# A change to a kernel

A Trainium2 kernel in Tile for eight cores. Each change is traced through the code before it is run; then its result is given, and at the end why.

## The reference

~~~python
import numpy as np
import jax
import jax.numpy as jnp
def _softmax(x, axis=-1):
    return jax.nn.softmax(x, axis=axis)
def _gelu(x):
    return jax.nn.gelu(x, approximate=True)
def _silu(x):
    return jax.nn.silu(x)
def _sigmoid(x):
    return jax.nn.sigmoid(x)
def _layernorm(x, axis=-1, eps=1e-05):
    m = jnp.mean(x, axis=axis, keepdims=True)
    v = jnp.var(x, axis=axis, keepdims=True)
    return (x - m) / jnp.sqrt(v + eps)
def _scatter_add(tgt, idx, src, axis=0):
    return tgt.at[idx].add(src)
def _segment_sum(src, seg, n):
    return jax.ops.segment_sum(src, seg, n)
kernel_name = 'mk_adj_resnorm_d2_adj_r2_a623fd'
def setup_float32(seed: int=0):
    np.random.seed(seed)
    _w = jnp.asarray
    def _rec_inputs():
        import jax
        import jax.numpy as jnp
        _gk = jax.random.key(0)
        x = -0.000929 + 1 * jax.random.normal(jax.random.fold_in(_gk, 1), (8192, 64), jnp.float32)
        _a = jax.random.bernoulli(jax.random.fold_in(_gk, 2), 0.000488281, (8192, 8192))
        _a = jnp.logical_or(_a, jnp.swapaxes(_a, -1, -2))
        _a = jnp.logical_or(_a, jnp.eye(8192, dtype=bool))
        _af = _a.astype(jnp.float32)
        adj = _af
        return (x, adj)
    x, adj = _rec_inputs()
    def _L0_gnn_setup():
        import jax, jax.numpy as jnp
        import numpy as np
        N, D_IN, D_OUT = (8192, 64, 64)
        AVG_DEG = 32.0
        L2_EPS = 1e-12
        key = jax.random.key(0)
        kx, ka, kw, kb = jax.random.split(key, 4)
        X = jax.random.normal(kx, (N, D_IN), dtype=jnp.float32)
        adj = (jax.random.uniform(ka, (N, N)) < AVG_DEG / N).astype(jnp.float32)
        bound = 1.0 / np.sqrt(2 * D_IN)
        W = jax.random.uniform(kw, (2 * D_IN, D_OUT), dtype=jnp.float32, minval=-bound, maxval=bound)
        b = jax.random.uniform(kb, (D_OUT,), dtype=jnp.float32, minval=-bound, maxval=bound)
        return {'X': X, 'adj': adj, 'W': W, 'b': b}
    _L0_gnn_all = _L0_gnn_setup()
    _L0_gnn_in = {k: v for k, v in _L0_gnn_all.items() if k in ('W', 'b')}
    del _L0_gnn_all
    def _L1_gnn_setup():
        import jax, jax.numpy as jnp
        import numpy as np
        N = 8192
        F = 64
        O = 64
        key = jax.random.key(0)
        k1, k2, k3 = jax.random.split(key, 3)
        features = jax.random.normal(k1, (N, F), dtype=jnp.float32)
        adj = jax.random.uniform(k2, (N, N), dtype=jnp.float32)
        W = jax.random.normal(k3, (O, 2 * F), dtype=jnp.float32)
        return {'features': features, 'adj': adj, 'W': W}
    _L1_gnn_all = _L1_gnn_setup()
    _L1_gnn_in = {k: v for k, v in _L1_gnn_all.items() if k in ('W',)}
    del _L1_gnn_all
    return {'x': x, 'adj': adj, 'L0_gnn_W': _L0_gnn_in['W'], 'L0_gnn_b': _L0_gnn_in['b'], 'L1_gnn_W': _L1_gnn_in['W']}
def reference_float32(x, adj, L0_gnn_W, L0_gnn_b, L1_gnn_W):
    import jax
    import jax.numpy as jnp
    def _L0_gnn_ref(X, adj, W, b):
        import jax, jax.numpy as jnp
        import numpy as np
        N, D_IN, D_OUT = (8192, 64, 64)
        AVG_DEG = 32.0
        L2_EPS = 1e-12
        deg = jnp.clip(jnp.sum(adj, axis=1, keepdims=True) + 1.0, 1.0, None)
        h_neigh = (adj @ X + X) / deg
        concat = jnp.concatenate([X, h_neigh], axis=1)
        z = concat @ W + b
        out = jax.nn.relu(z)
        norm = jnp.linalg.norm(out, axis=1, keepdims=True)
        return out / jnp.maximum(norm, L2_EPS)
    def _L1_gnn_ref(features, adj, W):
        import jax, jax.numpy as jnp
        import numpy as np
        N = 8192
        F = 64
        O = 64
        deg = jnp.sum(adj, axis=1, keepdims=True)
        neigh = adj @ features / (deg + 1.0)
        data = jnp.concatenate([features, neigh], axis=-1)
        return data @ W.T
    x = _layernorm(x + _L0_gnn_ref(x, adj, L0_gnn_W, L0_gnn_b), axis=-1)
    x = _layernorm(x + _L1_gnn_ref(x, adj, L1_gnn_W), axis=-1)
    return x
_drawn_inputs = setup_float32
def setup_float32(seed=0):
    import zlib
    import numpy as np
    out = dict(_drawn_inputs(seed))
    spreads = {}
    factors = {'L0_gnn_b': 2.874}
    for name, (base, spread) in spreads.items():
        noise = np.random.default_rng([zlib.crc32(name.encode()), seed]).standard_normal(out[name].shape)
        drawn = base * np.exp(spread * noise) if base else spread * noise
        out[name] = jnp.asarray(drawn.astype(out[name].dtype))
    for name, factor in factors.items():
        out[name] = (out[name] * factor).astype(out[name].dtype)
    return out
def setup_inputs():
    return {k: jnp.asarray(v).astype(jnp.bfloat16) for k, v in setup_float32(0).items()}
def reference(**inputs):
    out = reference_float32(**{k: v.astype(jnp.float32) for k, v in inputs.items()})
    return jax.tree.map(lambda v: v.astype(jnp.bfloat16), out)
~~~

## The kernel

This version passes the check below.

~~~python
from concourse import mybir, masks
import concourse.bass as bass
from concourse.libnrt import PhysicalAddress, get_dma_mask_from_physical, logical_to_physical_core_id
def input_shard_spec():
    return {"adj": (("core_a", "core_b", "hbm"), None), "x": (("core_a", "core_b", "hbm"), None)}
def kernel(tc, ins, outs):
    nc = tc.nc
    bf, f32 = mybir.dt.bfloat16, mybir.dt.float32
    OP = mybir.AluOpType
    AF = mybir.ActivationFunctionType
    x, adj, W0, b0, W1 = (ins[k] for k in ("x", "adj", "L0_gnn_W", "L0_gnn_b", "L1_gnn_W"))
    out = outs[0]
    GROUPS = [list(range(8))]
    NB = 32
    adj_r = adj[:, :].rearrange("(hr g i l) (a c) -> hr l g a i c", hr=2, g=4, i=32, l=4, a=4)
    adj_v = adj[:, :].rearrange("(hr gp g i l) (a s h c) -> hr l h gp a i g s c", hr=2, gp=2, g=2, i=32, l=4, a=4, s=2, h=2)
    x_v = x[:, :].rearrange("(h p l) f -> p h (l f)", h=2, p=128)
    out_v = out[:, :].rearrange("(c h p l) f -> h p c (l f)", c=8, h=2, p=128)
    ENG = {mybir.EngineType.DVE, mybir.EngineType.PE, mybir.EngineType.Activation, mybir.EngineType.Pool, mybir.EngineType.SP}
    with (
        tc.tile_pool(name="const", bufs=1) as cp,
        tc.tile_pool(name="ld", bufs=5) as lp,
        tc.tile_pool(name="adjT", bufs=1) as ap_,
        tc.tile_pool(name="work", bufs=3) as wp,
        tc.tile_pool(name="pset", bufs=1, space=bass.MemoryType.PSUM) as pset,
        tc.tile_pool(name="pacc", bufs=2, space=bass.MemoryType.PSUM) as pacc,
        tc.tile_pool(name="pm", bufs=2, space=bass.MemoryType.PSUM) as pm,
    ):
        xo = cp.tile([128, 8, 64], bf, name="xo")
        w0s = cp.tile([64, 2, 64], bf, name="w0s")
        w1r = cp.tile([64, 128], bf, name="w1r")
        bias = cp.tile([128, 64], bf, name="bias")
        nc.sync.dma_start(out=xo[:].rearrange("p (h l) f -> p h (l f)", h=2), in_=x_v)
        nc.scalar.dma_start(out=w0s[:], in_=W0[:, :].rearrange("(t k) n -> k t n", t=2))
        eps = cp.tile([128, 1], f32, name="eps")
        warm = cp.tile([128, 1], f32, name="warm")
        nc.vector.memset(eps[:], 1e-5)
        nc.scalar.activation(out=warm[:], in_=eps[:], func=AF.Sqrt)
        nc.scalar.dma_start(out=bias[:], in_=b0[None, :].to_broadcast([128, 64]))
        nc.scalar.dma_start(out=w1r[:], in_=W1[:, :])
        yall = [cp.tile([128, 8, 64], bf, name=f"ya{k}") for k in range(8)]
        xw = cp.tile([128, 8, 8, 65], bf, name="xw")
        og = [cp.tile([128, 8, 256], bf, name=f"og{h}") for h in range(2)]
        xwo = cp.tile([128, 8, 65], bf, name="xwo")
        z0 = cp.tile([128, 8, 64], f32, name="z0")
        d2 = cp.tile([128, 8], f32, name="d2")
        e2 = cp.tile([128, 8], f32, name="e2")
        identb = cp.tile([128, 128], bf, name="identb")
        identf = cp.tile([128, 128], f32, name="identf")
        zero = cp.tile([128, 128], bf, name="zero")
        w1c = cp.tile([64, 2, 64], f32, name="w1c")
        ob = [cp.tile([128, 4, 64], bf, name=f"ob{h}") for h in range(2)]
        ms_cm = tc.manual_schedule(engines=ENG)
        ms_cm.__enter__()
        masks.make_identity(nc, identb[:])
        masks.make_identity(nc, identf[:])
        cc_cm = tc.collective(replica_groups=GROUPS, shared_outs=[y[:] for y in yall] + [xw[:], og[0][:], og[1][:]], sems=11)
        cc = cc_cm.__enter__()
        nc.gpsimd.memset(xwo[:, :, 64:65], 1.0)
        nc.vector.memset(zero[:], 0.0)
        xto_p = pset.tile([64, 8, 128], bf, name="xto_p", tag="s0")
        xto = cp.tile([64, 8, 128], bf, name="xto")
        for k in range(8):
            nc.tensor.transpose(out=xto_p[:, k, :], in_=xo[:, k, :], identity=identb[:])
        nc.scalar.copy(out=xto[:, 0:4, :], in_=xto_p[:, 0:4, :])
        nc.vector.tensor_copy(out=xto[:, 4:8, :], in_=xto_p[:, 4:8, :])
        zo_p = [pset.tile([128, 8, 64], f32, name=f"zo_p{t}", tag=f"s{1 + t}") for t in range(2)]
        for t in range(2):
            for k in range(8):
                nc.tensor.matmul(out=zo_p[t][:, k, :], lhsT=xto[:, k, :], rhs=w0s[:, 1 - t, :], start=True, stop=True)
        nc.scalar.copy(out=xwo[:, 0:4, 0:64], in_=zo_p[0][:, 0:4, :])
        nc.vector.tensor_copy(out=xwo[:, 4:8, 0:64], in_=zo_p[0][:, 4:8, :])
        inc = cc.remote_dma_broadcast_einops(
            xw[:].rearrange("p e k f -> p (e k f)"), xwo[:].rearrange("p k f -> p (k f)"), remote_sem=cc.sems[8],
            repeat="R (m e) f -> S (R m) (e f)", sizes={"e": 8},
        )
        cc.wait_inc(cc.sems[8], inc, acquire=[xw[:]])
        def setup2():
            nc.vector.tensor_tensor(
                out=z0[:], in0=zo_p[1][:], in1=bias[:].unsqueeze(1).to_broadcast([128, 8, 64]), op=OP.add
            )
            wcen = cp.tile([64, 2, 64], f32, name="wcen")
            st, mv = cp.tile([64, 2, 6], f32, name="wst"), cp.tile([64, 2, 2], f32, name="wmv")
            w1p = pm.tile([64, 2, 64], f32, name="w1p", tag="m")
            nc.vector.tensor_copy(out=wcen[:, 0, :], in_=w1r[:, 64:128])
            nc.vector.tensor_tensor(out=wcen[:, 1, :], in0=w1r[:, 0:64], in1=identf[0:64, 0:64], op=OP.add)
            for t in range(2):
                nc.vector.bn_stats(out=st[:, t, :], in_=wcen[:, t, :])
            for t in range(2):
                nc.vector.bn_aggr(out=mv[:, t, :], in_=st[:, t, :])
            for t in range(2):
                nc.vector.tensor_scalar(out=wcen[:, t, :], in0=wcen[:, t, :], scalar1=mv[:, t, 0:1], scalar2=None, op0=OP.subtract)
            for t in range(2):
                nc.tensor.transpose(out=w1p[:, t, :], in_=wcen[:, t, :], identity=identf[0:64, 0:64])
            nc.scalar.copy(out=w1c[:], in_=w1p[:])
            for j in range(4):
                acc2.append(pset.tile([128, 512], f32, name=f"acc2{j}", tag=f"s{j}"))
                nc.tensor.matmul(out=acc2[j][:, 0:128], lhsT=zero[:], rhs=zero[:], start=True, stop=False, skip_group_check=True)
        acc2 = []
        def a2(rb):
            return acc2[rb // 2][:, 64 * (rb % 2):64 * (rb % 2) + 64]
        adjT = [ap_.tile([128, NB, 128], f32, name=f"aT{k}") for k in range(8)]
        aTb = [
            t[:].rearrange("p t i -> p (t i)").bitcast(bf).rearrange("p (t i two) -> p t i two", t=NB, two=2) for t in adjT
        ]
        st8 = [dict() for _ in range(8)]
        def wt(rb, name, shape, dt=f32):
            st8[rb][name] = wp.tile(shape, dt, name=name)
            return st8[rb][name]
        def load_t(rb, j):
            A = lp.tile([128, 2, 2, 256], f32, name="A")
            if rb < 7 or j < 2:
                nc.sync.dma_start(out=A[:].rearrange("p g s c -> p (g s c)").bitcast(bf), in_=adj_r[rb // 4, rb % 4, j])
            else:
                for g in range(2):
                    for c in range(2):
                        nc.sync.dma_start(out=A[:, g, c].bitcast(bf), in_=adj_v[rb // 4, rb % 4, j - 2, 1][:, :, g, c])
            st8[rb][j] = A
        def tr(rb, j, half):
            A = st8[rb][j]
            if rb < 7 or j < 2:
                nc.vector.transpose(
                    out=adjT[rb][:, 16 * half:16 * half + 16, 32 * j:32 * j + 32].rearrange("p t (s m) -> p t s m", s=2),
                    in_=A[:].rearrange("p s h (m t) -> h p t s m", t=16)[half],
                )
            else:
                t0 = 16 * (j - 2) + 8 * half
                nc.vector.transpose(
                    out=adjT[rb][:, t0:t0 + 8, 64:128].rearrange("p t (g i) -> p t g i", g=2),
                    in_=A[:].rearrange("p g s (m t) -> p t g (s m)", t=16)[:, 8 * half:8 * half + 8],
                )
        def cols(rb, k, e):
            return aTb[rb][:, 16 * (k // 4) + 2 * e + k % 4 // 2, :, k % 2]
        def l1(rb, h, lo=0, hi=8):
            if (h, lo) == (0, 0):
                st8[rb]["acc"] = pacc.tile([128, 65], f32, name="acc")
                nc.tensor.matmul(out=st8[rb]["acc"][:], lhsT=identb[:], rhs=xwo[:, rb, :], start=True, stop=False)
            acc = st8[rb]["acc"]
            for e in range(lo, hi):
                for k in range(4 * h, 4 * h + 4):
                    nc.tensor.matmul(
                        out=acc[:], lhsT=cols(rb, k, e), rhs=xw[:, e, k, :], start=False, stop=(k == 7 and e == 7)
                    )
        def ln_a0(rb):
            d1 = wt(rb, "d1", [128, 1])
            nc.vector.tensor_scalar(out=d1[:], in0=st8[rb]["acc"][:, 64:65], scalar1=1.0, scalar2=None, op0=OP.max)
        def ln_a(rb, fast):
            acc, d1 = st8[rb]["acc"], st8[rb]["d1"]
            z, zr = wt(rb, "z", [128, 64]), wt(rb, "zr", [128, 64])
            sq, ss, rn = wt(rb, "sq", [128, 64]), wt(rb, "ss", [128, 1]), wt(rb, "rn", [128, 1])
            nc.vector.scalar_tensor_tensor(out=z[:], in0=z0[:, rb, :], scalar=d1[:], in1=acc[:, 0:64], op0=OP.mult, op1=OP.add)
            nc.scalar.activation(out=zr[:], in_=z[:], func=AF.Relu)
            if fast:
                nc.vector.scalar_tensor_tensor(out=sq[:], in0=z[:], scalar=0.0, in1=z[:], op0=OP.max, op1=OP.mult, accum_out=ss[:])
            else:
                nc.scalar.activation(out=sq[:], in_=zr[:], func=AF.Square, accum_out=ss[:])
            nc.scalar.activation(out=rn[:], in_=ss[:], func=AF.Sqrt)
            nc.scalar.copy(out=d2[:, rb:rb + 1], in_=acc[:, 64:65])
            nc.gpsimd.tensor_scalar(out=e2[:, rb:rb + 1], in0=d2[:, rb:rb + 1], scalar1=d2[:, rb:rb + 1], scalar2=1e-5, op0=OP.mult, op1=OP.mult)
        def ln_n(rb):
            n = wt(rb, "n", [128, 1])
            nc.vector.scalar_tensor_tensor(
                out=n[:], in0=st8[rb]["d1"][:], scalar=1e-12, in1=st8[rb]["rn"][:], op0=OP.mult, op1=OP.max
            )
        def ln_b(rb):
            s = st8[rb]
            u, n, e1 = wt(rb, "u", [128, 64]), s["n"], wt(rb, "e1", [128, 1])
            nc.vector.scalar_tensor_tensor(out=u[:], in0=xo[:, rb, :], scalar=n[:], in1=s["zr"][:], op0=OP.mult, op1=OP.add)
            nc.vector.tensor_scalar(out=e1[:], in0=n[:], scalar1=n[:], scalar2=1e-5, op0=OP.mult, op1=OP.mult)
        def ln_c(rb):
            s = st8[rb]
            st, rs = wt(rb, "st", [128, 6]), wt(rb, "rs", [128, 1])
            nc.vector.bn_stats(out=st[:], in_=s["u"][:].unsqueeze(2).to_broadcast([128, 64, 2]))
            nc.scalar.activation(out=rs[:], in_=st[:, 2:3], func=AF.Sqrt, scale=1.0 / 64, bias=s["e1"][:])
        def ln_d(rb):
            nc.vector.reciprocal(out=st8[rb]["rs"][:], in_=st8[rb]["rs"][:])
        def pe_t(rb):
            ut_p = pm.tile([64, 128], f32, name="ut_p", tag="m")
            nc.tensor.transpose(out=ut_p[:], in_=st8[rb]["u"][:], identity=identf[:])
            st8[rb]["ut_p"] = ut_p
        def act_ut(rb):
            ut, ut_p = wt(rb, "ut", [64, 128]), st8[rb]["ut_p"]
            nc.scalar.copy(out=ut[:], in_=ut_p[:])
        def pe_y(rb):
            y_p = pm.tile([128, 64], f32, name="y_p", tag="m")
            nc.tensor.matmul(out=y_p[:], lhsT=st8[rb]["ut"][:], rhs=w1c[:, 0, :], start=True, stop=True)
            st8[rb]["y_p"] = y_p
        def send_y(rb):
            y_p = st8[rb]["y_p"]
            ymine = wt(rb, "ymine", [128, 64], bf)
            nc.scalar.activation(out=ymine[:], in_=y_p[:], func=AF.Copy, scale=st8[rb]["rs"][:])
            ya = yall[rb]
            inc = cc.remote_dma_broadcast_einops(
                ya[:].rearrange("p e f -> p (e f)"), ymine[:], remote_sem=cc.sems[rb],
                repeat="R (m e) f -> S (R m) (e f)", sizes={"e": 8},
            )
            cc.wait_inc(cc.sems[rb], inc, acquire=[ya[:]])
        def pe_s0(rb):
            rd = wt(rb, "rd", [128, 1])
            nc.gpsimd.tensor_scalar(out=rd[:], in0=st8[rb]["rs"][:], scalar1=d2[:, rb:rb + 1], scalar2=None, op0=OP.mult)
        def pe_s1(rb):
            s_p = pm.tile([128, 64], f32, name="s_p", tag="m")
            nc.tensor.matmul(out=s_p[:], lhsT=st8[rb]["ut"][:], rhs=w1c[:, 1, :], start=True, stop=True)
            st8[rb]["s_p"] = s_p
        def act_own(rb):
            s_p = st8[rb]["s_p"]
            own = wt(rb, "own", [128, 64], bf)
            nc.scalar.activation(out=own[:], in_=s_p[:], func=AF.Copy, scale=st8[rb]["rd"][:])
        def pe_s2(rb):
            nc.tensor.matmul(out=a2(rb), lhsT=identb[:], rhs=st8[rb]["own"][:], start=False, stop=False, skip_group_check=True)
        def l2(k, rb):
            for e in range(8):
                nc.tensor.matmul(
                    out=a2(rb), lhsT=cols(rb, k, e), rhs=yall[k][:, e, :],
                    start=False, stop=(k == 7 and e == 7), skip_group_check=True,
                )
        for rb in range(8):
            for g in range(4):
                load_t(rb, g)
        pid = nc.sync.partition_id()
        def run(kq):
            for k, q in kq:
                l2(k, q)
        done = set()
        NORM = [6, 10, 14, 17, 21, 25, 29]
        SLOT = 46
        WAIT = 3
        def todo(s, wait):
            return [
                (k, q) for k in range(7) for q in range(8)
                if (k, q) not in done and s >= NORM[k] + 2 + wait and s >= 4 * q + (3 if q < 7 else 2 + k // 4)
            ]
        def pairs(r):
            done.update(r)
            run(r)
        left = 0
        for s in range(31):
            t, j = divmod(s, 4)
            left = SLOT + min(0, left)
            at = {d: [p for p in range(7) if NORM[p] + d == s] for d in range(4)}
            tr(t, j, 0)
            for p in at[0]:
                ln_a0(p)
            for p in at[1]:
                ln_n(p)
            for p in at[2]:
                ln_c(p)
                act_ut(p)
            tr(t, j, 1)
            for p in at[0]:
                ln_a(p, False)
            for p in at[1]:
                ln_b(p)
            for p in at[2]:
                ln_d(p)
            if s == 2:
                setup2()
            for p in at[2]:
                pe_y(p)
                send_y(p)
                pe_s0(p)
                pe_s1(p)
                act_own(p)
                left -= 14
            if t < 7 and j == 3:
                l1(t, 0)
                l1(t, 1)
                left -= 64
            if t == 7 and j == 2:
                l1(t, 0)
                left -= 32
            r = todo(s, WAIT)[:max(0, left // 8)]
            left -= 8 * len(r)
            tail = r[-1:] if at[1] else []
            pairs(r[:len(r) - len(tail)])
            for p in at[1]:
                pe_t(p)
                left -= 4
            pairs(tail)
            for p in at[3]:
                pe_s2(p)
        tr(7, 3, 0)
        ln_c(6)
        act_ut(6)
        l1(7, 1, 0, 4)
        tr(7, 3, 1)
        ln_d(6)
        pe_y(6)
        send_y(6)
        pe_s0(6)
        l1(7, 1, 4, 8)
        ln_a0(7)
        ln_a(7, True)
        r = todo(31, 0)
        pairs(r[:6])
        pe_s1(6)
        act_own(6)
        ln_n(7)
        ln_b(7)
        ln_c(7)
        ln_d(7)
        pe_s0(7)
        pairs(r[6:10])
        pe_t(7)
        act_ut(7)
        pairs(r[10:12])
        pe_y(7)
        send_y(7)
        pe_s1(7)
        act_own(7)
        pe_s2(6)
        pairs(r[12:])
        pe_s2(7)
        run([(7, q) for q in range(8)])
        n2 = [dict() for _ in range(4)]
        def stat(j):
            s = n2[j]
            s["st"] = cp.tile([128, 2, 3], f32, name=f"st2{j}")
            s["rs"] = cp.tile([128, 2], f32, name=f"rs2{j}")
            s["nb"] = cp.tile([128, 2], f32, name=f"nb2{j}")
            nc.vector.bn_stats(
                out=s["st"][:].rearrange("p h c -> p (h c)"), in_=acc2[j][:, 0:128].rearrange("p (h f) -> p f h", h=2)
            )
            for h in range(2):
                nc.scalar.activation(
                    out=s["rs"][:, h:h + 1], in_=s["st"][:, h, 2:3], func=AF.Sqrt, scale=1.0 / 64,
                    bias=e2[:, 2 * j + h:2 * j + h + 1],
                )
        def norm(j):
            s = n2[j]
            nc.vector.reciprocal(out=s["rs"][:], in_=s["rs"][:])
            if j < 3:
                nc.vector.scalar_tensor_tensor(
                    out=s["nb"][:], in0=s["st"][:, :, 1], scalar=-1.0, in1=s["rs"][:], op0=OP.mult, op1=OP.mult
                )
            for h in range(2):
                o = ob[j // 2][:, 2 * (j % 2) + h, :]
                if h == 0 or j == 3:
                    nc.vector.tensor_scalar(
                        out=o, in0=a2(2 * j + h), scalar1=s["st"][:, h, 1:2], scalar2=s["rs"][:, h:h + 1],
                        op0=OP.subtract, op1=OP.mult,
                    )
                else:
                    nc.scalar.activation(
                        out=o, in_=a2(2 * j + h), func=AF.Identity, scale=s["rs"][:, h:h + 1], bias=s["nb"][:, h:h + 1]
                    )
        def send(h):
            for arm in tc.SwitchCoreId([mybir.EngineType.Pool], n=128):
                rank = arm.logical % 8
                dst = logical_to_physical_core_id(arm.logical - rank)
                to = PhysicalAddress.from_phys(dst)
                mask = get_dma_mask_from_physical(int(arm) % 128, dst)
                cc.remote_dma(
                    og[h][:, rank, :], ob[h][:].rearrange("p a f -> p (a f)"), remote_sem=cc.sems[9 + h],
                    pid=to.pnc, routing_id=to.rid, dma_engine_mask=mask,
                )
                if rank == 0:
                    total = sum(
                        bin(get_dma_mask_from_physical(logical_to_physical_core_id(arm.logical + r), dst)).count("1")
                        for r in range(8)
                    )
                    cc.wait_inc(cc.sems[9 + h], total, acquire=[og[h][:]])
        stat(0)
        stat(1)
        norm(0)
        stat(2)
        norm(1)
        send(0)
        stat(3)
        norm(2)
        norm(3)
        send(1)
        cc_cm.__exit__(None, None, None)
        ms_cm.__exit__(None, None, None)
        with tc.If(pid == 0):
            for h in range(2):
                nc.sync.dma_start(out=out_v[h], in_=og[h][:])
~~~

## The check

Each version is built for the chip and then run in the instruction-level simulator with its race detector on. The run must end, and the outputs must be finite and agree with the reference within bounds. A version can fail by a data race, a semaphore race, a deadlock, NaN or inf, wrong values, a read of memory that it has not written, or a refusal by the build. The simulator fills memory that was never written with NaN and refuses most reads of bytes that still belong to an earlier tile. Tile gives a tile its slot at its first write; tiles of one tag take their slots in the order in which the code first writes them, while other ready work may be reordered; a deadlock over slots is found when the kernel is built.

## Change 1, to the kernel above

~~~diff
--- before.py
+++ after.py
@@ -222,46 +222,43 @@
             for k, q in kq:
                 l2(k, q)
         done = set()
-        NORM = [6, 10, 14, 17, 21, 25, 29]
+        NORM = [13, 20, 28, 36, 44, 51]
+        STEPS = [[h, h + 1, h + 3, h + 4, h + 5, h + 6] for h in NORM] + [[59, 60, 61, 62, 63, 64]]
+        SENT = [st[5] // 2 for st in STEPS]
         SLOT = 46
         WAIT = 3
         def todo(s, wait):
             return [
                 (k, q) for k in range(7) for q in range(8)
-                if (k, q) not in done and s >= NORM[k] + 2 + wait and s >= 4 * q + (3 if q < 7 else 2 + k // 4)
+                if (k, q) not in done and s >= SENT[k] + wait and s >= 4 * q + (3 if q < 7 else 2 + k // 4)
             ]
         def pairs(r):
             done.update(r)
             run(r)
+        def dve(step):
+            for p in range(7):
+                if step in STEPS[p]:
+                    j = STEPS[p].index(step)
+                    (ln_a0, lambda p: ln_a(p, p == 6), ln_n, ln_b, ln_c, ln_d)[j](p)
+                    if j == 4:
+                        act_ut(p)
         left = 0
         for s in range(31):
             t, j = divmod(s, 4)
             left = SLOT + min(0, left)
-            at = {d: [p for p in range(7) if NORM[p] + d == s] for d in range(4)}
-            tr(t, j, 0)
-            for p in at[0]:
-                ln_a0(p)
-            for p in at[1]:
-                ln_n(p)
-            for p in at[2]:
-                ln_c(p)
-                act_ut(p)
-            tr(t, j, 1)
-            for p in at[0]:
-                ln_a(p, False)
-            for p in at[1]:
-                ln_b(p)
-            for p in at[2]:
-                ln_d(p)
+            for p in range(6):
+                if STEPS[p][3] // 2 == s - 1:
+                    pe_t(p)
+                    left -= 4
+            for half in range(2):
+                tr(t, j, half)
+                dve(2 * s + half)
+                for p in range(6):
+                    if STEPS[p][3] == 2 * s == STEPS[p][4] - 1 and half == 0:
+                        pe_t(p)
+                        left -= 4
             if s == 2:
                 setup2()
-            for p in at[2]:
-                pe_y(p)
-                send_y(p)
-                pe_s0(p)
-                pe_s1(p)
-                act_own(p)
-                left -= 14
             if t < 7 and j == 3:
                 l1(t, 0)
                 l1(t, 1)
@@ -271,24 +268,30 @@
                 left -= 32
             r = todo(s, WAIT)[:max(0, left // 8)]
             left -= 8 * len(r)
-            tail = r[-1:] if at[1] else []
-            pairs(r[:len(r) - len(tail)])
-            for p in at[1]:
-                pe_t(p)
-                left -= 4
-            pairs(tail)
-            for p in at[3]:
-                pe_s2(p)
+            pairs(r[:1])
+            for p in range(6):
+                if s == SENT[p]:
+                    pe_y(p)
+                    send_y(p)
+                    pe_s0(p)
+                    pe_s1(p)
+                    act_own(p)
+                    left -= 14
+                if s == SENT[p] + 1:
+                    pe_s2(p)
+            pairs(r[1:])
         tr(7, 3, 0)
+        ln_b(6)
+        l1(7, 1, 0, 4)
+        pe_t(6)
+        tr(7, 3, 1)
         ln_c(6)
         act_ut(6)
-        l1(7, 1, 0, 4)
-        tr(7, 3, 1)
         ln_d(6)
+        l1(7, 1, 4, 8)
         pe_y(6)
         send_y(6)
         pe_s0(6)
-        l1(7, 1, 4, 8)
         ln_a0(7)
         ln_a(7, True)
         r = todo(31, 0)
~~~

### Trace

Step 1. The hunks in order.
- Hunk 1a: `NORM` becomes six half-step starts. `STEPS` gives six steps per block, with block 6 at 59..64. `SENT[p] = st[5] // 2`.
- Hunk 1b: `todo` gates on `SENT[k] + wait` instead of `NORM[k] + 2 + wait`.
- Hunk 1c: `dve(step)` dispatches `ln_a0, ln_a, ln_n, ln_b, ln_c, ln_d`, plus `act_ut` with `ln_c`. `ln_a(6)` turns fast.
- Hunk 1d: `pe_t` moves to two places in the loop (pool `pm`, tag `m`, two banks). The old `at[...]` work goes.
- Hunk 2a: `pe_y`, `send_y`, `pe_s0`, `pe_s1`, `act_own` and `pe_s2` now sit between `pairs(r[:1])` and `pairs(r[1:])`.
- Hunk 2b: in the tail, `ln_b(6)` and `pe_t(6)` are added and the second half of `l1(7, 1, ...)` moves ahead of `pe_y(6)`.

Step 2. Numbers for `STEPS` and `SENT`.
p0: 13,14,16,17,18,19, sent 9. p1: 20,21,23,24,25,26, sent 13. p2: 28..34, sent 17. p3: 36..42, sent 21. p4: 44..50, sent 25. p5: 51,52,54,55,56,57, sent 28. p6: 59..64, sent 64 // 2 = 32.
The loop covers steps 0 to 61. For p6 it issues `ln_a0` at 59, `ln_a` at 60 and `ln_n` at 61. The tail supplies `ln_b`, `ln_c`, `act_ut` and `ln_d`. Every stage of every block is issued once.

Step 3. Is `acc` complete in program order before `ln_a0`, and is its slot free in time? `l1(t)` is issued at s = 4t+3: 3, 7, 11, 15, 19, 23, 27. `ln_a0` falls at s = 6, 10, 14, 18, 22, 25, 29, always later. With `pacc` at two slots, acc(2) at s=11 needs the readers of acc(0), the last of them at step 14 (s=7). acc(6) at s=27 needs step 45 (s=22), and acc(7) at s=30 needs step 52 (s=26). No cycle arises over these slots.

Step 4. Does `pe_t` come between `ln_b` and `act_ut`? For p0, `ln_b` is at 17 (s=8); `STEPS[p][3] // 2 == s - 1` holds at s=9, before `dve(18)` with `act_ut(0)`. p5 has 55, then `pe_t` at s=28, then step 56. For p1, `ln_b` is at 24, and `24 == 2*12 == 25 - 1` issues `pe_t(1)` in half 0 of s=12, ahead of `act_ut` at 25. These orders hold.

Step 5. Does the first condition also fire for the even cases? For p1, 24 // 2 = 12 = s - 1 at s=13, so `pe_t(1)` is issued again. The same happens for p2, p3 and p4 at s = 17, 21 and 25. The second `ut_p` is written and never read, since `act_ut` has already run and `pe_y` reads `ut`. Its source `u(1)` is still in place, because `u` has three slots and u(4) is written only at step 48.
The rotation of tag `m` for p1 is first ut_p in X, second ut_p in Y after `act_own(0)`, y_p in X after `act_ut(1)`, and s_p in Y after the unread transpose. All of these releases come from instructions already issued. The cost is extra PE work, with neither a deadlock nor a wrong value.

Step 6. Are the operands of `pe_y` and `send_y` ready? `rs` is finished by `ln_d` at `STEPS[p][5]`, in slot SENT[p] itself, and the sends follow `dve` there. `pe_s2(p)` at SENT+1 follows `act_own(p)`, and the `acc2` banks were opened in `setup2` at s=2. For p5 this gives s=28 and s=29, both inside the loop. `ln_a(6, True)` writes `sq` and `ss` on VectorE from `z` in SBUF, the same form as block 7, so its operands are legal. Its `zr` is still written by ScalarE, and `ln_b(6)` reads that.

Step 7. Tail order. `l1(7, 1, 0, 4)` reads column blocks 16 + 2e + {0,1} for e = 0..3, so 16..23. `tr(7, 3, 0)` wrote those with `t0 = 16`. `l1(7, 1, 4, 8)` reads 24..31 after `tr(7, 3, 1)`. `pe_t(6)` follows `ln_b(6)` and precedes `act_ut(6)`. This part is sound.

Step 8. Does every pair (k, q) still reach `l2`? In the loop with `WAIT = 3`, k=0 opens at s=12, k=4 at 28, and k=5 at 31, which is past the last trip. The eight pairs of k=5 are therefore left to `r = todo(31, 0)`, where 31 >= 28 admits them. For q=7 the second test is 31 >= 30 or 31, so it is met.
For k=6 the test is `s >= SENT[k] + wait`, that is 31 >= 32 + 0, which is false. The old test was 31 >= 29 + 2 + 0, which was true.

Step 9. Is k=6 picked up anywhere else? After `r` the matmuls into `acc2` come only from slices of `r`, `pe_s2` and `run([(7, q) for q in range(8)])`. `r[:6]`, `r[6:10]`, `r[10:12]` and `r[12:]` together cover `r` once and add nothing. `todo` is not called again, so `l2(6, q)` is issued for no q.
`yall[6]` is broadcast by `send_y(6)` and its increment is awaited, but no matmul reads it. Whether an acquired tile without a reader troubles the builder is not shown in the printed lines.

Step 10. What does the loss do to the result? `a2(q)` sums `adjT` times y over k = 0..7 and e = 0..7, so without k=6 one block of 128 nodes on each of the eight cores drops out: 1024 of 8192 neighbours. With about nine ones per adjacency row, most rows lose one or more neighbour terms. Rows of block 6 also lose their diagonal term. `e2` and `own` still use the full degree. Group closure does not depend on k=6: `stop` is set at k=7, e=7, and the banks were opened with zeros. The sums therefore stay finite and `norm` normalises wrong sums.

Step 11. Weighing. The duplicate transposes are harmless and the slot rotations close. The certain fault, on every schedule, is `SENT[6] = 32` against `todo(31, 0)`, which omits all eight pairs of k=6. Nothing printed raises a race, a cycle or NaN before the comparison. The forecast is finite outputs that miss the bounds over a large share of rows.

Verdict before the run: it gives wrong values (chance of passing: 3 in 100).

### Result

The version gave wrong values.

~~~text
AssertionError: relative error 1.041121e-01 > 2e-2
assert 0.10411209523022977 < 0.02
~~~

## Trying a fix

Steps 8 and 9 found this fault: `SENT[6]` is 32, so `todo(31, 0)` admits no pair of k=6. The message's 1.041121e-01 against 2e-2 is a finite comparison failure, as those missing sums would give. The late call, already behind `send_y(6)`, has to ask at 32.

~~~diff
--- before.py
+++ after.py
@@ -295,5 +295,5 @@
         ln_a0(7)
         ln_a(7, True)
-        r = todo(31, 0)
+        r = todo(32, 0)
         pairs(r[:6])
         pe_s1(6)
~~~

At 32 all eight pairs of k=6 pass both tests, and `done` still keeps every earlier pair from being issued twice. The slices of `r` cover the longer list, and `send_y(6)` stands before them, so the reads of `yall[6]` wait for its count. All come before the k=7 matmuls that close the groups. The remaining risk is a race that the missing reads hid, or a second source of error; both look small. Chance of passing: 93 in 100.

The patched version passed the check.

The pass confirms that the eight pairs of k=6 were the missing work and that their reads of `yall[6]` bring no reported race; the patched version was not run on a chip. The patch cures the fault and adds no ordering beyond the reads themselves. It gives up no part of the change. Starting block 6 a half-step earlier, so that its last step is 63, would also satisfy `todo(31, 0)`; no run tested that. The repeated `pe_t` of blocks 1 to 4 remains.

## Why change 1 failed

The deciding rule is the kernel's own gate: a pair with k below 7 is issued only if some call of `todo` passes an `s` no smaller than the block's readiness plus `wait`, and the last call is the last chance. Before the change, block 6 met that call at exact equality, 29 + 2 + 0 = 31, with no slack. The new table moved its readiness one step later and left the argument of the call alone. The matmuls are absent from the program, so a chip would compute the same wrong sums (not run).

The trace in hindsight. Step 8 decided it, step 9 showed that nothing else picks the block up, and step 10 that the result stays finite.

The deciding steps 8, 9 and 10 hold: the patched version differs in that one argument and passes.

Step 9 left open whether an acquired tile without a reader troubles the builder; the result settles that it did not, since the run reached the comparison. The trace named no second fault, and the pass showed none.

To carry over. When a software pipeline's readiness table is re-timed, evaluate the gate at the final call for the last block, and count the issued work items against the full set (here 56), since a block that opens one step too late is dropped silently.
